# A change to a kernel

A Trainium2 kernel in raw Bass. Each change is traced through the code before it is run; then its result is given, and at the end why.

## The inputs

From the reference program:

~~~python
kernel_name = 'mk_seq_preln_d1_jaxref_r8_4e3b61'
~~~

The reference program's inputs, by name, type and shape:

~~~text
L0_attn_in_seq: float32 [16, 256, 128]
L0_attn_t_k: float32 [128, 128]
L0_attn_t_v: float32 [128, 128]
L0_attn_t_q: float32 [128, 128]
L0_attn_W1: float32 [32, 128]
L0_attn_b1: float32 [32]
L0_attn_W2: float32 [128, 32]
L0_attn_b2: float32 [128]
L0_ffn_attn_norm_w: float32 [128]
L0_ffn_ffn_norm_w: float32 [128]
L0_ffn_qkv_w: float32 [128, 1536]
L0_ffn_qkv_b: float32 [1536]
L0_ffn_proj_w: float32 [1024, 128]
L0_ffn_proj_b: float32 [128]
L0_ffn_attn_sink: float32 [16]
L0_ffn_gate_w: float32 [128, 32]
L0_ffn_gate_b: float32 [32]
L0_ffn_W_up: float32 [32, 128, 256]
L0_ffn_W_down: float32 [32, 128, 128]
~~~

## The kernel

This version passes the check below. Parts that the changes do not touch are left out, as marked.

~~~python
from contextlib import ExitStack
import concourse.bass as bass
import concourse.mybir as mybir
F32 = mybir.dt.float32
BF16 = mybir.dt.bfloat16
I32 = mybir.dt.int32
U32 = mybir.dt.uint32
ALU = mybir.AluOpType
ACT = mybir.ActivationFunctionType
AX = mybir.AxisListType
P = 128
SEQS, TOK, D = 16, 256, 128
TPS = TOK // P
TILES = SEQS * TPS
HID = 32
LR = 0.001
GRAD_SCALE = -LR * 2.0 / (TOK * D)
HEADS, KV, DH = 16, 4, 64
PAIRS = HEADS // 2
HALF = DH // 2
QKV = (HEADS + 2 * KV) * DH
UNITS = 12
CHUNKS = 3 * TPS
EXPERTS, TOPK, DFF = 32, 4, 128
EPS = 1e-5
TINY = 1e-30
INV_SQRT_2PI = 0.3989422804014327
REGION = SEQS * TOK + P
MAX_TILES = 160
GROUP = 4
GROUPS = MAX_TILES // GROUP
TAIL = MAX_TILES - SEQS * TOK * TOPK // P
ROWS = EXPERTS * REGION + TAIL * P
def tiles(ap):
    return ap.rearrange("p (t d) -> p t d", t=TPS)
def hold(eng, sem, value, held):
    eng.wait_ge(sem, value)
    eng.sem_inc(held, 1)
def after(eng, sem, value):
    if not isinstance(value, int) or value > 0:
        eng.wait_ge(sem, value)
def pair_heads(p):
    g2, j = p // 4, p % 4
    return (2 * g2) * 4 + j, (2 * g2 + 1) * 4 + j
def unit(u):
    j, kind = u // 3, u % 3
    if kind < 2:
        p = 2 * j + kind
        return [p], True, slice(2 * p, 2 * p + 2)
    return [2 * j, 2 * j + 1], False, slice(4 * j, 4 * j + 4)
def program(nc, a, out):
    with ExitStack() as ctx:
        def sb(name, shape, dt=F32):
            return ctx.enter_context(nc.sbuf_tensor(name, shape, dt))
        m = {"nc": nc, "a": a, "out": out}
        m["x"] = sb("x_all", [P, TILES, D])
        m["ident"] = sb("ident_sb", [P, P])
# ... lines 58 to 60 left out
        m["before"] = sb("before_bf", [P, P], BF16)
# ... lines 62 to 66 left out
        m["norms"] = sb("norms_sb", [P, 2])
# ... lines 68 to 72 left out
        m["masksum"] = sb("masksum", [P, EXPERTS], BF16)
# ... lines 74 to 76 left out
        m["slots"] = sb("slots_all", [P, TILES, TOPK])
# ... lines 78 to 82 left out
        m["xs"] = nc.dram_tensor("expert_rows", [ROWS, D], F32, kind="Internal").ap()
        m["ys"] = nc.dram_tensor("expert_out", [MAX_TILES * P, D], F32, kind="Internal").ap()
        for n in ("attn_loaded", "moe_loaded", "tail_zeroed"):
            m[n] = ctx.enter_context(nc.semaphore(n))
# ... lines 87 to 91 left out
ATTN_LOADS, MOE_LOADS = 4, 2
def prepare(m):
    nc, a = m["nc"], m["a"]
    with ExitStack() as ctx:
        def sb(name, shape, dt=F32):
            return ctx.enter_context(nc.sbuf_tensor(name, shape, dt))
        def sem(name):
            return ctx.enter_context(nc.semaphore(name))
        NB = QKV + D + EXPERTS
# ... lines 101 to 131 left out
        def _(sp):
            for dst, src in small + [(m["gate"][:], a["gate"])]:
                sp.dma_start(dst, src).then_inc(loaded, 16)
            for dst, src in attn:
                sp.dma_start(dst, src).then_inc(m["attn_loaded"], 16)
            for dst, src in moe:
                sp.dma_start(dst, src).then_inc(m["moe_loaded"], 16)
            sp.wait_ge(filled, 1)
            for j in range(TAIL):
                row = EXPERTS * REGION + j * P
                sp.dma_start(m["xs"][row:row + P, :], m["zeros"][:]).then_inc(m["tail_zeroed"], 16)
            sp.wait_ge(loaded, 16 * (len(small) + 1))
        @block.gpsimd
        def _(pool):
            nc.gpsimd.memset(m["zeros"][:], 0.0).then_inc(filled, 1)
            nc.gpsimd.memset(m["neghalf"][:], -0.5)
            nc.gpsimd.memset(m["ones_bf"][:], 1.0)
            nc.gpsimd.memset(m["masksum"][:], 0.0)
# ... lines 150 to 152 left out
            def step(ins):
                n[0] += 1
                ins.then_inc(step_done, 1)
                v.wait_ge(step_done, n[0])
            v.wait_ge(loaded, 16 * (len(small) + 1))
            V.tensor_copy(m["ident_bf"][:], m["ident"][:])
            V.tensor_copy(m["before"][:], before_f[:])
# ... lines 160 to 170 left out
                step(V.tensor_scalar(pick[:], part[:], m["ident"][0:3, r:r + 1], None, ALU.mult))
                step(V.tensor_tensor(m["bias3"][:], m["bias3"][:], pick[:], ALU.add))
                src, dst = dst, src
def layers(m):
    nc, x, ident = m["nc"], m["x"], m["ident"]
    fast, fast2, b1 = m["fast"], m["fast2"], m["b1"]
    with ExitStack() as ctx:
        def sb(name, shape, dt=F32):
            return ctx.enter_context(nc.sbuf_tensor("l_" + name, shape, dt))
        def ps(name):
            return ctx.enter_context(nc.psum_tensor("l_" + name, [P, 512], F32))
# ... lines 182 to 195 left out
        qT = sb("qT", [P, 2, PAIRS, TOK])
        kpad = sb("kpad", [P, 2, 2, 2, TOK])
        vv = sb("vv", [P, 2, TPS, KV * DH])
        mx, nm, es, sums, rec = (sb(n, [P, 2, 4]) for n in "mx nm es sums rec".split())
        prob, probT = sb("prob", [P, 2, 512]), sb("probT", [P, 2, 512])
        yT = sb("yT", [P, 2, PAIRS, TOK])
        xx, x2, x2sq, h2 = (sb(n, [P, TPS, D]) for n in "xx x2 x2sq h2".split())
        ss, h2T = sb("ss", [P, TPS]), sb("h2T", [P, TOK])
        glog, top, idx = sb("glog", [P, TPS, EXPERTS]), sb("top", [P, TPS, 8]), sb("idx", [P, TPS, 8], U32)
        idxf, ntop, wsum = sb("idxf", [P, TPS, 8]), sb("ntop", [P, TPS]), sb("wsum", [P, TPS])
        wexp, wrec = sb("wexp", [P, TPS, TOPK]), sb("wrec", [P, TPS])
        hot, prod = sb("hot", [P, TPS, TOPK, EXPERTS]), sb("prod", [P, TPS, TOPK, EXPERTS])
        picked, place = sb("picked", [P, TPS, EXPERTS], BF16), sb("place", [P, TPS, EXPERTS])
        slotf, slot = sb("slotf", [P, TPS, TOPK]), sb("slot", [P, TPS * TOPK], U32)
        score = [ps(f"score{i}") for i in range(3)]
        turned = [ps(f"turned{i}") for i in range(2)]
        side_q, side_f, side_g = ps("side_q"), ps("side_f"), ps("side_g")
        names = (
            "ready stat0 rs0 xn xT_ps xT z_ps zT a_ps aT az_ps a_tok z expo gelu tanh slope apdf sloped "
            "rT_ps rT hr_ps h r dh_ps da g_ps w out_ps x1 "
            "stat small norms hn hn_ps hT qkv_ps cos sin added qk_ps qk_out v_out "
            "s_ps mx nm es_in exped den rec normed t_ps probT y_ps yT "
            "proj_ps xx x2 ss rms2 h2 h2_ps h2T gate_ps glog top w_in wexp wrec idx idxf hot picked rank_ps "
            "place prod slotf slot sent x_sum held_v held_p").split()
        s = {n: ctx.enter_context(nc.semaphore("l_" + n)) for n in names}
        block = ctx.enter_context(nc.Block())
        FIRST, LAST = 4, SEQS - 3
        def live(k):
            return not isinstance(k, int) or 0 <= k < SEQS
        def run(eng, iteration):
            for n in range(FIRST):
                iteration(n, n % 2)
            with eng.Fori(0, (LAST + 1 - FIRST) // 2) as j:
                for par in range(2):
                    iteration(j * 2 + (FIRST + par), par)
            for n in range(LAST + 1, SEQS + 4):
                iteration(n, n % 2)
        def tile_of(q, t):
            return bass.ds(q * TPS + t, 1)
        def at_unit(n, par, u):
            A, p = n - 3, (par + 1) % 2
            if u >= UNITS:
                A, p, u = A + 1, 1 - p, u - UNITS
            elif u < 0:
                A, p, u = A - 1, 1 - p, u + UNITS
            return A, p, u, A * UNITS + (u + 1)
        @block.tensor
        def _(pe):
            mm, tr = nc.tensor.matmul, nc.tensor.transpose
            def bias(dst, c0, c1):
                mm(dst, m["ones_bf"][0:3, :], m["bias3"][:, c0:c1], start=True, stop=False)
# ... lines 247 to 268 left out
            def turn_probs(n, par, u):
                A, ap, u, done = at_unit(n, par, u)
                if not live(A):
                    return
                after(pe, s["yT"], done - 2)
                pe.wait_ge(s["normed"], done)
                for k in range(4):
                    ins = tr(turned[u % 2][:, k * P:(k + 1) * P], prob[:, u % 2, k * P:(k + 1) * P], ident[:])
                ins.then_inc(s["t_ps"], 1)
# ... lines 278 to 294 left out
            def x_turn(n, par):
                F = n
                if not live(F):
                    return
                after(pe, s["hT"], n - 1)
                pe.wait_ge(s["xn"], F * TPS + TPS)
                for t in range(TPS):
                    ins = tr(side_f[:, t * P:(t + 1) * P], xn[:, t, :], ident[:])
                ins.then_inc(s["xT_ps"], 1)
            def z_products(n, par):
                F, O = n, n - 1
                if not (live(F) or live(O)):
                    return
                if live(F):
                    pe.wait_ge(s["xT"], F + 1)
                    ins = mm(side_f[:, 0:TOK], m["tkT"][:], xnT[:, par, :], start=True, stop=True)
                else:
                    pe.wait_ge(s["hT"], O)
                if live(O):
                    ins = mm(side_f[:, TOK:], m["tqT"][:], xnT[:, 1 - par, :], start=True, stop=True)
                ins.then_inc(s["z_ps"], 1)
            def a_products(n, par):
                F, O = n, n - 1
                if not (live(F) or live(O)):
                    return
                pe.wait_ge(s["zT"], n + 1)
                after(pe, s["w"], 3 * n)
                if live(F):
                    ins = mm(side_f[0:HID, 0:TOK], fast[:, 0:HID], zT[:, 0, :], start=True, stop=True)
                if live(O):
                    ins = mm(side_f[0:HID, TOK:], fast[:, 0:HID], zT[:, 1, :], start=True, stop=True)
                ins.then_inc(s["a_ps"], 1)
            def z_rows(n, par):
                F = n
                if not live(F):
                    return
                pe.wait_ge(s["aT"], n + 1)
                for t in range(TPS):
                    mm(side_f[:, P + t * P:P + (t + 1) * P], xnT[:, par, t * P:(t + 1) * P], m["tkT"][:],
                       start=True, stop=True)
                for t in range(TPS):
                    ins = tr(side_f[:, t * HID:(t + 1) * HID], aT[:, 0, t * P:(t + 1) * P], ident[0:HID, 0:HID])
                ins.then_inc(s["az_ps"], 1)
            def residual_cols(n, par):
                F = n
                if not live(F):
                    return
                pe.wait_ge(s["a_tok"], F + 1)
                pe.wait_ge(s["z"], F + 1)
                mm(side_f[:, 0:TOK], dkvT[:], xnT[:, par, :], start=True, stop=False)
                pe.wait_ge(s["gelu"], n + 1)
                mm(side_f[:, 0:TOK], fast2[:], hT2[:, 0, :], start=False, stop=True).then_inc(s["rT_ps"], 1)
            def residual_rows(n, par):
                F = n
# ... lines 349 to 359 left out
            def hidden_grad(n, par):
                F = n
                if not live(F):
                    return
                pe.wait_ge(s["h"], F + 1)
                pe.wait_ge(s["r"], F + 1)
                for t in range(TPS):
                    ins = mm(side_f[:, t * HID:(t + 1) * HID], rT[:, t * P:(t + 1) * P], fast[:, HID:],
                             start=True, stop=True)
                ins.then_inc(s["dh_ps"], 1)
            def output(n, par):
                O = n - 1
                if not live(O):
                    return
                after(pe, s["da"], n + 1 if live(n) else 0)
                if not live(n):
                    pe.wait_ge(s["gelu"], n + 1)
                for t in range(TPS):
                    dst, tok = side_f[:, t * P:(t + 1) * P], slice(t * P, (t + 1) * P)
                    mm(dst, xnT[:, 1 - par, tok], m["tqT"][:], start=True, stop=False)
                    ins = mm(dst, hT2[:, 1, tok], fast2[:], start=False, stop=True)
                ins.then_inc(s["out_ps"], 1)
            def gradients(n, par):
                F, B = n, n - 4
                if not live(F):
                    return
                pe.wait_ge(s["da"], F + 1)
                after(pe, s["place"], 3 * (B + 1))
                for t in range(TPS):
                    mm(side_g[:, HID:2 * HID], r[:, t, :], h[:, t, 0:HID], start=(t == 0), stop=(t == TPS - 1))
                for t in range(TPS):
                    mm(side_g[0:HID + 1, P:2 * P], h[:, t, :], r[:, t, :], start=(t == 0), stop=(t == TPS - 1))
                for t in range(TPS):
                    mm(side_g[:, 0:HID], z[:, t, :], da[:, t, :], start=(t == 0), stop=(t == TPS - 1))
                for t in range(TPS):
                    ins = mm(side_g[0:HID, 2 * P:2 * P + 1], da[:, t, :], h[:, t, HID:HID + 1],
                             start=(t == 0), stop=(t == TPS - 1))
                ins.then_inc(s["g_ps"], 1)
            def norm_turn(n, par):
                O = n - 1
                if not live(O):
                    return
                pe.wait_ge(s["x1"], O + 1)
                pe.wait_ge(s["hn"], O * TPS + TPS)
                for t in range(TPS):
                    ins = tr(side_f[:, t * P:(t + 1) * P], hn[:, t, :], ident[:])
                ins.then_inc(s["hn_ps"], 1)
            def qkv(n, par, c):
                N = n - 2
                if not live(N):
                    return
                t, part = c % 2, (2, 0, 1)[c // 2]
                if c == 0:
                    pe.wait_ge(s["hT"], N + 1)
                after(pe, s["qk_out"], N * CHUNKS + c)
                bias(side_q[:], part * 512, (part + 1) * 512)
                mm(side_q[:], hT[:, t * P:(t + 1) * P], m["wqkv"][:, part * 512:(part + 1) * 512],
                   start=False, stop=True).then_inc(s["qkv_ps"], 1)
            def qk_turn(n, par, c):
                N = n - 2
                if not live(N):
                    return
                if c < 2:
                    pe.wait_ge(s["v_out"], N * TPS + c + 1)
                pe.wait_ge(s["added"], N * CHUNKS + c + 1)
                for k in range(2 if c < 2 else 4):
                    ins = tr(side_q[:, k * P:(k + 1) * P], t_cos[:, k * P:(k + 1) * P], ident[:])
                ins.then_inc(s["qk_ps"], 1)
            def project(n, par, t):
                B = n - 4
                cols = slice(t * P, (t + 1) * P)
                bias(side_g[:, cols], QKV, QKV + D)
                for p in range(PAIRS):
                    ins = mm(side_g[:, cols], yT[:, par, p, cols], m["wproj"][:, p, :], start=False,
                             stop=(p == PAIRS - 1))
                ins.then_inc(s["proj_ps"], 1)
            def project_second(n, par):
                B = n - 4
                if not live(B):
                    return
                after(pe, s["w"], 3 * (n if live(n - 1) else 0))
                pe.wait_ge(s["yT"], B * UNITS + UNITS - 1)
                project(n, par, 1)
            def project_first(n, par):
                B = n - 4
                if not live(B):
                    return
                pe.wait_ge(s["yT"], B * UNITS + UNITS)
                project(n, par, 0)
            def h2_turn(n, par):
                B = n - 4
                if not live(B):
                    return
                pe.wait_ge(s["h2"], B * TPS + TPS)
                for t in range(TPS):
                    ins = tr(side_g[:, t * P:(t + 1) * P], h2[:, t, :], ident[:])
                ins.then_inc(s["h2_ps"], 1)
            def gate(n, par):
                B = n - 4
                if not live(B):
                    return
                pe.wait_ge(s["h2T"], B + 1)
                for t in range(TPS):
                    cols = slice(t * EXPERTS, (t + 1) * EXPERTS)
                    bias(side_g[:, cols], QKV + D, QKV + D + EXPERTS)
                    ins = mm(side_g[:, cols], h2T[:, t * P:(t + 1) * P], m["gate"][:], start=False, stop=True)
                ins.then_inc(s["gate_ps"], 1)
            def ranks(n, par):
                B = n - 4
                if not live(B):
                    return
                pe.wait_ge(s["picked"], B * TPS + TPS)
                for t in range(TPS):
                    cols = slice(t * EXPERTS, (t + 1) * EXPERTS)
                    mm(side_g[:, cols], m["ones_bf"][:], m["masksum"][:], start=True, stop=False)
                    if t == 1:
                        mm(side_g[:, cols], m["ones_bf"][:], picked[:, 0, :], start=False, stop=False)
                    ins = mm(side_g[:, cols], m["before"][:], picked[:, t, :], start=False, stop=True)
                ins.then_inc(s["rank_ps"], 1)
# ... lines 479 to 481 left out
            def iteration(n, par):
                for u in range(UNITS):
                    scores(n, par, u + 2)
                    if u % 2 == 0:
                        qkv(n, par, u // 2)
                    values(n, par, u - 1)
                    if u % 2 == 1:
                        qk_turn(n, par, u // 2)
                    for stage in side.get(u, []):
                        stage(n, par)
                    turn_probs(n, par, u)
            pe.wait_ge(s["ready"], 4)
            pe.wait_ge(m["attn_loaded"], ATTN_LOADS * 16)
            run(pe, iteration)
        @block.vector
        def _(v):
            V = nc.vector
            def softmax(n, par, u):
                A, ap, u0, done = at_unit(n, par, u)
                A1, ap1, u1, done1 = at_unit(n, par, u + 1)
                if live(A):
                    cols = unit(u0)[2]
                    b, w = u0 % 2, cols.stop - cols.start
                    v.wait_ge(s["exped"], done)
                    V.tensor_tensor(sums[:, b, 0:w], sums[:, b, 0:w], es[:, b, 0:w], ALU.add).then_inc(s["den"], 1)
                if live(A1):
                    cols1 = unit(u1)[2]
                    b1_, w1 = u1 % 2, cols1.stop - cols1.start
                    sink = m["negsink"][:, cols1]
                    v.wait_ge(s["s_ps"], done1)
                    V.tensor_reduce(mx[:, b1_, 0:w1], score[u1 % 3][:].rearrange("p (h k) -> p h k", h=w1), AX.X,
                                    ALU.max).then_inc(s["mx"], 1)
                if live(A):
                    v.wait_ge(s["den"], done)
                    V.reciprocal(rec[:, b, 0:w], sums[:, b, 0:w]).then_inc(s["rec"], 1)
                if live(A1):
                    v.wait_ge(s["mx"], done1)
                    V.scalar_tensor_tensor(out=nm[:, b1_, 0:w1], in0=mx[:, b1_, 0:w1], scalar=-0.125, in1=sink,
                                           op0=ALU.mult, op1=ALU.min).then_inc(s["nm"], 1)
                if live(A):
                    v.wait_ge(s["rec"], done)
                    k = 512 // w
                    for j in range(w):
                        ins = V.tensor_scalar(prob[:, b, j * k:(j + 1) * k], prob[:, b, j * k:(j + 1) * k],
                                              rec[:, b, j:j + 1], None, ALU.mult)
                    ins.then_inc(s["normed"], 1)
                if live(A1):
                    v.wait_ge(s["nm"], done1)
                    V.tensor_tensor(es[:, b1_, 0:w1], nm[:, b1_, 0:w1], sink, ALU.subtract).then_inc(s["es_in"], 1)
            def x_norm(n, par):
                F = n + 1
                if not live(F):
                    return
                after(v, s["xT_ps"], F)
                for t in range(TPS):
                    V.tensor_scalar(xn[:, t, :], x[:, tile_of(F, t), :].squeeze(1), mv0[:, tile_of(F, t), 0],
                                    rstd0[:, tile_of(F, t)], ALU.subtract, ALU.mult).then_inc(s["xn"], 1)
            def a_bias(n, par):
                F, O = n, n - 1
                if not (live(F) or live(O)):
                    return
                lo, hi = (0 if live(F) else TOK), (512 if live(O) else TOK)
                v.wait_ge(s["a_ps"], n + 1)
                V.tensor_scalar(aT[:].rearrange("p a t -> p (a t)")[:, lo:hi], side_f[0:HID, lo:hi], b1[:], TINY,
                                ALU.add, ALU.add).then_inc(s["aT"], 1)
            def a_rows(n, par):
                F = n
                if not live(F):
                    return
                v.wait_ge(s["az_ps"], F + 1)
                V.tensor_copy(a_tok[:], tiles(side_f[:, 0:TPS * HID])).then_inc(s["a_tok"], 1)
                V.tensor_copy(z[:], tiles(side_f[:, P:P + TOK])).then_inc(s["z"], 1)
                v.wait_ge(s["a_tok"], F + 1)
                V.scalar_tensor_tensor(out=expo[:], in0=a_tok[:], scalar=0.25, in1=a_tok[:],
                                       op0=ALU.mult, op1=ALU.mult).then_inc(s["expo"], 1)
                V.reciprocal(inv[:], a_tok[:]).then_inc(s["slope"], 1)
            def slope_pdf(n, par):
                F = n
# ... lines 560 to 571 left out
            def slope_cdf(n, par):
                F = n
                if not live(F):
                    return
                v.wait_ge(s["hr_ps"], F + 1)
                V.tensor_copy(h[:], tiles(side_f[:, 0:TPS * (HID + 1)])).then_inc(s["h"], 1)
                V.tensor_copy(r[:], tiles(side_f[:, P:P + TOK])).then_inc(s["r"], 1)
                v.wait_ge(s["h"], F + 1)
                V.tensor_tensor(cdf[:], inv[:], h[:, :, 0:HID], ALU.mult).then_inc(s["slope"], 1)
                v.wait_ge(s["apdf"], F + 1)
                v.wait_ge(s["slope"], 6 * F + 6)
                V.tensor_tensor(cdf[:], cdf[:], apdf[:], ALU.add).then_inc(s["sloped"], 1)
            def hidden_grad(n, par):
                F = n
                if not live(F):
                    return
                v.wait_ge(s["sloped"], F + 1)
                v.wait_ge(s["dh_ps"], F + 1)
                V.tensor_tensor(da[:], tiles(side_f[:, 0:TPS * HID]), cdf[:], ALU.mult).then_inc(s["da"], 1)
            def output(n, par):
                O = n - 1
# ... lines 593 to 603 left out
            def normed_rows(n, par):
                O = n - 1
                if not live(O):
                    return
                v.wait_ge(s["norms"], O + 1)
                for t in range(TPS):
                    V.tensor_scalar(hn[:, t, :], x[:, tile_of(O, t), :].squeeze(1), mv[:, t, 0:1], rms[:, t:t + 1],
                                    ALU.subtract, ALU.mult).then_inc(s["hn"], 1)
            def update(n, par):
                F = n - 1
                if not live(F):
                    return
                v.wait_ge(s["g_ps"], F + 1)
                V.scalar_tensor_tensor(out=fast[:], in0=side_g[:, 0:2 * HID], scalar=GRAD_SCALE, in1=fast[:],
                                       op0=ALU.mult, op1=ALU.add).then_inc(s["w"], 1)
                V.scalar_tensor_tensor(out=fast2[:], in0=side_g[0:HID + 1, P:2 * P], scalar=GRAD_SCALE,
                                       in1=fast2[:], op0=ALU.mult, op1=ALU.add).then_inc(s["w"], 1)
                V.scalar_tensor_tensor(out=b1[:], in0=side_g[0:HID, 2 * P:2 * P + 1], scalar=GRAD_SCALE,
                                       in1=b1[:], op0=ALU.mult, op1=ALU.add).then_inc(s["w"], 1)
            def rope(n, par, c):
                N = n - 2
# ... lines 625 to 638 left out
            def attended(n, par):
                B = n - 4
# ... lines 641 to 643 left out
                for t in range(TPS):
                    V.tensor_scalar(xx[:, t, :], x[:, tile_of(B, t), :].squeeze(1), mean_all[:, tile_of(B, t)],
                                    rs_all[:, tile_of(B, t)], ALU.subtract, ALU.mult).then_inc(s["xx"], 1)
                v.wait_ge(s["xx"], TPS * B + TPS)
                v.wait_ge(s["proj_ps"], TPS * B + TPS)
                V.tensor_tensor(x2[:], tiles(side_g[:, 0:TOK]), xx[:], ALU.add).then_inc(s["x2"], 1)
                v.wait_ge(s["x2"], B + 1)
                for t in range(TPS):
                    V.tensor_tensor_reduce(out=x2sq[:, t, :], in0=x2[:, t, :], in1=x2[:, t, :], scale=1.0,
                                           scalar=0.0, op0=ALU.mult, op1=ALU.add,
                                           accum_out=ss[:, t:t + 1]).then_inc(s["ss"], 1)
            def h2_rows(n, par):
                B = n - 4
                if not live(B):
                    return
                after(v, s["sent"], B * (TPS * TOPK * 16))
                v.wait_ge(s["rms2"], 2 * B + 2)
                for t in range(TPS):
                    V.tensor_scalar(h2[:, t, :], x2[:, t, :], ss[:, t:t + 1], None, ALU.mult).then_inc(s["h2"], 1)
            def pick(n, par):
                B = n - 4
                if not live(B):
                    return
                v.wait_ge(s["gate_ps"], B + 1)
                V.tensor_copy(glog[:], side_g[:, 0:TPS * EXPERTS].rearrange("p (t e) -> p t e", t=TPS)) \
                    .then_inc(s["glog"], 1)
                hold(v, s["glog"], B + 1, s["held_v"])
                for t in range(TPS):
                    V.max(top[:, t, :], glog[:, t, :]).then_inc(s["top"], 1)
                v.wait_ge(s["top"], TPS * B + TPS)
                V.tensor_scalar(ntop[:], top[:, :, 0], -1.0, None, ALU.mult).then_inc(s["w_in"], 1)
                for t in range(TPS):
                    V.max_index(idx[:, t, :], top[:, t, :], glog[:, t, :]).then_inc(s["idx"], 1)
            def one_hot(n, par):
                B = n - 4
# ... lines 679 to 683 left out
                for t in range(TPS):
                    V.tensor_tensor(hot[:, t], m["iota_e"][:, None, :].broadcast_to([P, TOPK, EXPERTS]),
                                    idxf[:, t, 0:TOPK][:, :, None].broadcast_to([P, TOPK, EXPERTS]), ALU.is_equal) \
                        .then_inc(s["hot"], 1)
                v.wait_ge(s["hot"], TPS * B + TPS)
                with nc.allow_low_precision("sums of four 0/1 values, exact in bfloat16"):
                    for t in range(TPS):
                        V.tensor_reduce(picked[:, t, :], hot[:, t].rearrange("p k e -> p e k"), AX.X, ALU.add) \
                            .then_inc(s["picked"], 1)
            def places(n, par):
                B = n - 4
                if not live(B):
                    return
                v.wait_ge(s["rank_ps"], B + 1)
                V.tensor_tensor(place[:], side_g[:, 0:TPS * EXPERTS].rearrange("p (t e) -> p t e", t=TPS),
                                m["base_e"][:, None, :].broadcast_to([P, TPS, EXPERTS]), ALU.add) \
                    .then_inc(s["place"], 1)
                for t in range(TPS):
                    v.wait_ge(s["place"], 3 * B + 1 + t)
                    V.tensor_tensor(m["masksum"][:], m["masksum"][:], picked[:, t, :], ALU.add) \
                        .then_inc(s["place"], 1)
                for t in range(TPS):
                    V.tensor_tensor(prod[:, t], hot[:, t], place[:, t, :][:, None, :]
                                    .broadcast_to([P, TOPK, EXPERTS]), ALU.mult).then_inc(s["prod"], 1)
                v.wait_ge(s["prod"], TPS * B + TPS)
                V.tensor_reduce(slotf[:], prod[:], AX.X, ALU.add).then_inc(s["slotf"], 1)
                v.wait_ge(s["slotf"], B + 1)
                V.tensor_copy(m["slots"][:, bass.ds(B * TPS, TPS), :], slotf[:])
                V.tensor_copy(slot[:].rearrange("p (t k) -> p t k", t=TPS), slotf[:]).then_inc(s["slot"], 1)
                v.wait_ge(s["wexp"], TPS * B + TPS)
                V.reciprocal(wrec[:], wsum[:]).then_inc(s["wrec"], 1)
                v.wait_ge(s["wrec"], B + 1)
                V.tensor_tensor(m["weights"][:, bass.ds(B * TPS, TPS), :], wexp[:],
                                wrec[:, :, None].broadcast_to([P, TPS, TOPK]), ALU.mult)
            side = {0: [update], 2: [a_bias], 3: [attended, a_rows], 4: [h2_rows], 5: [slope_pdf],
                    6: [slope_cdf], 7: [hidden_grad, pick], 8: [one_hot], 9: [output], 10: [normed_rows, places],
                    11: [x_norm]}
            def iteration(n, par):
                for u in range(UNITS):
                    softmax(n, par, u)
                    if u % 2 == 0:
                        rope(n, par, u // 2)
                    for stage in side.get(u, []):
                        stage(n, par)
            V.memset(hT2[HID:HID + 1, :, :], 1.0).then_inc(s["ready"], 1)
# ... lines 729 to 738 left out
        def _(act):
            A_ = nc.scalar
# ... lines 741 to 755 left out
            def take_probs(n, par, u):
                A, ap, u, done = at_unit(n, par, u)
                if not live(A):
                    return
                act.wait_ge(s["t_ps"], done)
                after(act, s["y_ps"], done - 2)
                A_.copy(probT[:, u % 2, :], turned[u % 2][:]).then_inc(s["probT"], 1)
            def take_y(n, par, u):
                A, ap, u, done = at_unit(n, par, u)
                if not live(A):
                    return
                pairs, second, _ = unit(u)
                act.wait_ge(s["y_ps"], done)
                if second:
                    A_.copy(yT[:, ap, pairs[0], P:TOK], turned[u % 2][:, 0:P]).then_inc(s["yT"], 1)
                else:
                    A_.copy(yT[:, ap, pairs[0]:pairs[0] + 2, 0:P],
                            turned[u % 2][:, 0:2 * P].rearrange("p (k t) -> p k t", k=2)).then_inc(s["yT"], 1)
            def xT_out(n, par):
                if not live(n):
                    return
                act.wait_ge(s["xT_ps"], n + 1)
                A_.copy(xnT[:, par, :], side_f[:, 0:TOK]).then_inc(s["xT"], 1)
            def zT_out(n, par):
                F, O = n, n - 1
                if not (live(F) or live(O)):
                    return
                lo, hi = (0 if live(F) else 1), (2 if live(O) else 1)
                act.wait_ge(s["z_ps"], n + 1)
                A_.copy(zT[:, lo:hi, :], side_f[:].rearrange("p (a t) -> p a t", a=2)[:, lo:hi, :]) \
                    .then_inc(s["zT"], 1)
            def gelus(n, par):
                F, O = n, n - 1
                if not (live(F) or live(O)):
                    return
                lo, hi = (0 if live(F) else 1), (2 if live(O) else 1)
                act.wait_ge(s["aT"], n + 1)
                A_.activation(hT2[0:HID, lo:hi, :], aT[:, lo:hi, :], ACT.Gelu).then_inc(s["gelu"], 1)
                if live(F):
                    act.wait_ge(s["expo"], F + 1)
                    A_.activation(tanh[:], expo[:], ACT.Tanh).then_inc(s["tanh"], 1)
            def rT_out(n, par):
                if not live(n):
                    return
                act.wait_ge(s["rT_ps"], n + 1)
                A_.copy(rT[:], side_f[:, 0:TOK]).then_inc(s["rT"], 1)
            def hT_out(n, par):
                O = n - 1
                if not live(O):
                    return
                after(act, s["qkv_ps"], O * CHUNKS)
                act.wait_ge(s["hn_ps"], O + 1)
                A_.activation(hT[:], side_f[:, 0:TOK], ACT.Copy, scale=m["norms"][:, 0:1]).then_inc(s["hT"], 1)
            def v_out(n, par, c):
                N = n - 2
                if not live(N):
                    return
                act.wait_ge(s["sin"], 2 * (N * CHUNKS + c) + 2)
                after(act, s["y_ps"], (N - 1) * UNITS)
                A_.copy(vv[:, par, c, :], side_q[:, KV * DH:2 * KV * DH]).then_inc(s["v_out"], 1)
            def qk_out(n, par, c):
                N = n - 2
# ... lines 818 to 831 left out
            def h2T_out(n, par):
                B = n - 4
                if not live(B):
                    return
                act.wait_ge(s["h2_ps"], B + 1)
                A_.activation(h2T[:], side_g[:, 0:TOK], ACT.Copy, scale=m["norms"][:, 1:2]).then_inc(s["h2T"], 1)
            def weights(n, par):
                B = n - 4
                if not live(B):
                    return
                act.wait_ge(s["w_in"], B + 1)
                for t in range(TPS):
                    A_.activation(wexp[:, t, :], top[:, t, 0:TOPK], ACT.Exp, bias=ntop[:, t:t + 1],
                                  accum_out=wsum[:, t:t + 1]).then_inc(s["wexp"], 1)
            side = {0: [xT_out], 1: [zT_out], 4: [gelus], 5: [rT_out, h2T_out], 8: [weights], 11: [hT_out]}
            def iteration(n, par):
                for u in range(UNITS):
                    take_probs(n, par, u - 1)
                    take_y(n, par, u - 2)
                    exps(n, par, u + 1)
                    if u in (0, 2):
                        v_out(n, par, u // 2)
                    if u % 2 == 1:
                        qk_out(n, par, u // 2)
                    for stage in side.get(u, []):
                        stage(n, par)
# ... lines 858 to 860 left out
        def _(pool):
            g = nc.gpsimd
            def rope_add(n, par, c):
                N = n - 2
                if not live(N):
                    return
                w = (4 if c < 2 else 8) * DH
                pool.wait_ge(s["sin"], 2 * (N * CHUNKS + c) + 2)
                g.tensor_tensor(t_cos[:, 0:w], t_cos[:, 0:w], t_sin[:, 0:w], ALU.add).then_inc(s["added"], 1)
            def norms(n, par):
                O = n - 1
# ... lines 872 to 875 left out
                g.tensor_copy(mean_all[:, bass.ds(O * TPS, TPS)], mv[:, :, 0])
                pool.wait_ge(s["small"], O * 6 + 1)
                g.tensor_tensor(rs[:], rs[:], m["neghalf"][:, 0:TPS], ALU.pow).then_inc(s["small"], 1)
                pool.wait_ge(s["small"], O * 6 + 2)
                g.tensor_tensor(sq[:], rs[:], rs[:], ALU.mult).then_inc(s["small"], 1)
                g.tensor_copy(rs_all[:, bass.ds(O * TPS, TPS)], rs[:])
                pool.wait_ge(s["small"], O * 6 + 3)
                g.tensor_tensor(sq[:], sq[:], mv[:, :, 1], ALU.mult).then_inc(s["small"], 1)
                hold(pool, s["small"], O * 6 + 4, s["held_p"])
                g.tensor_scalar(sq[:], sq[:], EPS, None, ALU.add).then_inc(s["small"], 1)
                pool.wait_ge(s["small"], O * 6 + 5)
                g.tensor_tensor(sq[:], sq[:], m["neghalf"][:, 0:TPS], ALU.pow).then_inc(s["small"], 1)
                pool.wait_ge(s["small"], O * 6 + 6)
                g.tensor_tensor(rms[:], sq[:], rs[:], ALU.mult).then_inc(s["norms"], 1)
            def rms2(n, par):
                B = n - 4
                if not live(B):
                    return
                hold(pool, s["ss"], B * 2 + 2, s["held_p"])
                g.tensor_scalar(ss[:], ss[:], 1.0 / D, EPS, ALU.mult, ALU.add).then_inc(s["rms2"], 1)
                pool.wait_ge(s["rms2"], 2 * B + 1)
                g.tensor_tensor(ss[:], ss[:], m["neghalf"][:, 0:TPS], ALU.pow).then_inc(s["rms2"], 1)
                xt = x[:, bass.ds(B * TPS, TPS), :]
                g.tensor_tensor(xt, xt, x2[:], ALU.add).then_inc(s["x_sum"], 1)
            def send(n, par):
                B = n - 4
                if not live(B):
                    return
                pool.wait_ge(s["h2"], TPS * B + TPS)
                hold(pool, s["slot"], B + 1, s["held_p"])
                for t in range(TPS):
                    for k in range(TOPK):
                        g.indirect_dma_start(m["xs"], bass.IndirectOffsetOnAxis(
                            ap=slot[:, t * TOPK + k:t * TOPK + k + 1], axis=0), h2[:, t, :], None) \
                            .then_inc(s["sent"], 16)
            side = {3: [rms2], 9: [norms], 11: [send]}
            def iteration(n, par):
                for u in range(UNITS):
                    if u % 2 == 0:
                        rope_add(n, par, u // 2)
                    for stage in side.get(u, []):
                        stage(n, par)
            g.memset(kpad[:], 0.0).then_inc(s["ready"], 1)
            pool.wait_ge(s["stat0"], 2 * TILES)
            g.tensor_scalar(rstd0[:], mv0[:, :, 1], EPS, None, ALU.add).then_inc(s["rs0"], 1)
            pool.wait_ge(s["rs0"], 1)
            g.tensor_tensor(rstd0[:], rstd0[:], m["neghalf"][:], ALU.pow).then_inc(s["rs0"], 1)
            pool.wait_ge(s["rs0"], 2)
            g.memset(rs[:], 0.0).then_inc(s["ready"], 1)
            run(pool, iteration)
            pool.wait_ge(s["sent"], SEQS * TPS * TOPK * 16)
def experts(m):
    nc, ident = m["nc"], m["ident"]
    with ExitStack() as ctx:
        def sb(name, shape, dt=F32):
            return ctx.enter_context(nc.sbuf_tensor(name, shape, dt))
        def sem(name):
            return ctx.enter_context(nc.semaphore("e_" + name))
# ... lines 934 to 944 left out
        turn, place = sb("turn", [P, 2, TILES, TOPK]), sb("e_place", [P, TILES, TOPK])
# ... lines 946 to 948 left out
        p_xy = [ctx.enter_context(nc.psum_tensor(f"e_xy{b}", [P, 512], F32)) for b in range(2)]
        p_h = [ctx.enter_context(nc.psum_tensor(f"e_h{b}", [P, 512], F32)) for b in range(2)]
        p_up = [ctx.enter_context(nc.psum_tensor(f"e_up{b}", [P, GROUP, 2 * DFF], F32)) for b in range(2)]
# ... lines 952 to 956 left out
        N = GROUPS // 2
        @block.sync
        def _(sp):
# ... lines 960 to 962 left out
            with sp.Fori(0, EXPERTS) as e:
                r = sp.value_load(pad_t[0:1, bass.ds(e, 1)], min_val=0, max_val=ROWS - P)
                sp.dma_start(m["xs"][bass.ds(r, P), :], zeros[:]).then_inc(s["padded"], 16)
            sp.wait_ge(s["padded"], EXPERTS * 16)
            sp.wait_ge(m["tail_zeroed"], TAIL * 16)
            def load(g, b):
                for j in range(GROUP):
                    r = sp.value_load(row_t[0:1, bass.ds(g * GROUP + j, 1)], min_val=0, max_val=ROWS - P)
                    sp.dma_start(xt[:, b, j, :], m["xs"][bass.ds(r, P), :]).then_inc(arrived[b], 16)
            load(0, 0)
            load(1, 1)
# ... lines 974 to 979 left out
        @block.gpsimd
        def _(pool):
            nc.gpsimd.memset(place[:], 0.0)
            nc.gpsimd.memset(upto[:], 1.0).then_inc(s["step"], 1)
            pool.wait_ge(s["step"], 1)
            nc.gpsimd.affine_select(out=upto[:], in_=upto[:], compare_op=ALU.is_ge, fill=0.0, base=0,
                                    pattern=[[1, EXPERTS], [-1, EXPERTS]], channel_multiplier=0).then_inc(s["init"], 1)
            g = nc.gpsimd
            pool.wait_ge(s["planned"], 1)
            for e in range(1, EXPERTS):
                g.tensor_scalar(turn[:, e % 2], m["slots"][:], float(e * REGION), jump[:, e - 1:e], ALU.is_ge,
                                ALU.mult).then_inc(s["place"], 1)
                pool.wait_ge(s["place"], 2 * e - 1)
                g.tensor_tensor(place[:], place[:], turn[:, e % 2], ALU.add).then_inc(s["place"], 1)
                pool.wait_ge(s["place"], 2 * e)
            g.tensor_tensor(m["slots"][:], m["slots"][:], place[:], ALU.add)
        @block.vector
        def _(v):
            V = nc.vector
            n_ = [1]
            def step(ins):
                n_[0] += 1
                ins.then_inc(s["step"], 1)
                v.wait_ge(s["step"], n_[0])
# ... lines 1004 to 1039 left out
        def _(act_):
            A = nc.scalar
            act_.wait_ge(s["planned"], 1)
            act_.sem_inc(s["used"], 2)
            with act_.Fori(0, N) as n:
                for b in range(2):
                    act_.wait_ge(s["xT_ps"], 2 * n + b + 1)
                    A.activation(xT[:, b], p_xy[b][:].rearrange("p (j t) -> p j t", j=GROUP), ACT.Copy,
                                 scale=m["norms"][:, 1:2]).then_inc(s["xT"], 1)
                for b in range(2):
                    act_.wait_ge(s["up_ps"], 2 * n + b + 1)
# ... lines 1051 to 1093 left out
def combine(m):
    nc, x = m["nc"], m["x"]
    BUFS = 4
    with ExitStack() as ctx:
        def sb(name, shape, dt=F32):
            return ctx.enter_context(nc.sbuf_tensor(name, shape, dt))
        def sem(name):
            return ctx.enter_context(nc.semaphore("c_" + name))
# ... lines 1102 to 1108 left out
        @block.gpsimd
        def _(pool):
            pool.wait_ge(ready, 1)
            for t in range(TILES):
                b = t % BUFS
                if t >= BUFS:
                    pool.wait_ge(part, TOPK * (t - BUFS + 1))
                for k in range(TOPK):
                    nc.gpsimd.indirect_dma_start(rows[:, b, k, :], None, m["ys"], bass.IndirectOffsetOnAxis(
                        ap=idx[:, t * TOPK + k:t * TOPK + k + 1], axis=0)).then_inc(gathered[b], 16)
        @block.vector
        def _(v):
            V = nc.vector
            V.tensor_copy(idx[:].rearrange("p (t k) -> p t k", t=TILES), m["slots"][:]).then_inc(ready, 1)
            with v.Fori(0, TILES // BUFS) as n:
                for b in range(BUFS):
                    v.wait_ge(gathered[b], (n + 1) * (TOPK * 16))
                    v.wait_ge(written[b], n * 16 + 16)
                    t = n * BUFS + b
                    for k in range(TOPK):
                        base = x[:, bass.ds(t, 1), :].squeeze(1) if k == 0 else acc[:, b, :]
                        if k:
                            v.wait_ge(part, n * (BUFS * TOPK) + b * TOPK + k)
                        V.scalar_tensor_tensor(out=acc[:, b, :], in0=rows[:, b, k, :],
                                               scalar=m["weights"][:, bass.ds(t, 1), k], in1=base,
                                               op0=ALU.mult, op1=ALU.add).then_inc(part, 1)
        @block.sync
        def _(sp):
            for b in range(BUFS):
                sp.sem_inc(written[b], 16)
            out = m["out"]
            with sp.Fori(0, TILES // BUFS) as n:
                for b in range(BUFS):
                    sp.wait_ge(part, n * (BUFS * TOPK) + (b + 1) * TOPK)
                    sp.dma_start(out[bass.ds((n * BUFS + b) * P, P), :], acc[:, b, :]).then_inc(written[b], 16)
            for b in range(BUFS):
                sp.wait_ge(written[b], (TILES // BUFS + 1) * 16)
# ... lines 1146 to 1149 left out
    split = np.concatenate([np.arange(0, DH, 2), np.arange(1, DH, 2)])
# ... lines 1151 to 1176 left out
def kernel(**inputs):
    import numpy as np
    import concourse.bacc as bacc
    from concourse.bass_utils import run_bass_kernel_spmd
    nc = bacc.Bacc("TRN2", target_bir_lowering=False, num_devices=1)
    arrays = {"in_" + k: np.ascontiguousarray(v) for k, v in _layout(inputs).items()}
    a = {k[3:]: nc.dram_tensor(k, v.shape, mybir.dt.from_np(v.dtype), kind="ExternalInput").ap()
         for k, v in arrays.items()}
    out = nc.dram_tensor("out_x", [SEQS * TOK, D], F32, kind="ExternalOutput").ap()
    program(nc, a, out)
    r = run_bass_kernel_spmd(nc, [arrays], core_ids=[0])
    return r.results[0]["out_x"].reshape(SEQS, TOK, D)
~~~

## The check

Each version is built for the chip and then run in the instruction-level simulator with its race detector on. The run must end, and the outputs must be finite and agree with the reference within bounds. A version can fail by a data race, a semaphore race, a deadlock, NaN or inf, wrong values, a read of memory that it has not written, or a refusal by the build. The simulator fills memory that was never written with NaN and refuses most reads of bytes that still belong to an earlier tile. The race detector takes semaphore waits and drains, with what follows from them, as order. Queue order serves between TensorE's matmuls and transposes, except in the row-tile case below; on another engine it does not order a compute instruction's write after an earlier compute instruction's read, whatever the distance. It also counts as data races, when nothing orders them, two engines on one PSUM bank and 32-partition quadrant, reads included; two matmuls from different row tiles of one tiling mode into one bank and quadrant; and two Pool instructions in which different Q7 cores both read or both write the same 16 partitions, the cores being counted from each operand's start partition. A wait on an engine's compute instruction covers its earlier compute instructions. Most reads of SBUF or PSUM bytes last written under another tensor's name are refused, padding included.

## Change 1, to the kernel above

~~~diff
--- before.py
+++ after.py
@@ -199,7 +199,8 @@
         mx, nm, es, sums, rec = (sb(n, [P, 2, 4]) for n in "mx nm es sums rec".split())
         prob, probT = sb("prob", [P, 2, 512]), sb("probT", [P, 2, 512])
         yT = sb("yT", [P, 2, PAIRS, TOK])
-        xx, x2, x2sq, h2 = (sb(n, [P, TPS, D]) for n in "xx x2 x2sq h2".split())
+        xx, x2, x2sq = (sb(n, [P, TPS, D]) for n in "xx x2 x2sq".split())
+        h2 = sb("h2", [P, 2, TPS, D])
         ss, h2T = sb("ss", [P, TPS]), sb("h2T", [P, TOK])
         glog, top, idx = sb("glog", [P, TPS, EXPERTS]), sb("top", [P, TPS, 8]), sb("idx", [P, TPS, 8], U32)
         idxf, ntop, wsum = sb("idxf", [P, TPS, 8]), sb("ntop", [P, TPS]), sb("wsum", [P, TPS])
@@ -216,10 +217,10 @@
             "stat small norms hn hn_ps hT qkv_ps cos sin added qk_ps qk_out v_out "
             "s_ps mx nm es_in exped den rec normed t_ps probT y_ps yT "
             "proj_ps xx x2 ss rms2 h2 h2_ps h2T gate_ps glog top w_in wexp wrec idx idxf hot picked rank_ps "
-            "place prod slotf slot sent x_sum held_v held_p").split()
+            "place prod masksum slotf slot sent x_sum held_v held_p").split()
         s = {n: ctx.enter_context(nc.semaphore("l_" + n)) for n in names}
         block = ctx.enter_context(nc.Block())
-        FIRST, LAST = 4, SEQS - 3
+        FIRST, LAST = 6, SEQS - 3
         def live(k):
             return not isinstance(k, int) or 0 <= k < SEQS
         def run(eng, iteration):
@@ -228,7 +229,7 @@
             with eng.Fori(0, (LAST + 1 - FIRST) // 2) as j:
                 for par in range(2):
                     iteration(j * 2 + (FIRST + par), par)
-            for n in range(LAST + 1, SEQS + 4):
+            for n in range(LAST + 1, SEQS + 5):
                 iteration(n, n % 2)
         def tile_of(q, t):
             return bass.ds(q * TPS + t, 1)
@@ -384,7 +385,7 @@
                 if not live(F):
                     return
                 pe.wait_ge(s["da"], F + 1)
-                after(pe, s["place"], 3 * (B + 1))
+                after(pe, s["place"], B + 1)
                 for t in range(TPS):
                     mm(side_g[:, HID:2 * HID], r[:, t, :], h[:, t, 0:HID], start=(t == 0), stop=(t == TPS - 1))
                 for t in range(TPS):
@@ -452,7 +453,7 @@
                     return
                 pe.wait_ge(s["h2"], B * TPS + TPS)
                 for t in range(TPS):
-                    ins = tr(side_g[:, t * P:(t + 1) * P], h2[:, t, :], ident[:])
+                    ins = tr(side_g[:, t * P:(t + 1) * P], h2[:, par, t, :], ident[:])
                 ins.then_inc(s["h2_ps"], 1)
             def gate(n, par):
                 B = n - 4
@@ -498,7 +499,7 @@
             V = nc.vector
             def softmax(n, par, u):
                 A, ap, u0, done = at_unit(n, par, u)
-                A1, ap1, u1, done1 = at_unit(n, par, u + 1)
+                A1, ap1, u1, done1 = at_unit(n, par, u + 2)
                 if live(A):
                     cols = unit(u0)[2]
                     b, w = u0 % 2, cols.stop - cols.start
@@ -656,10 +657,10 @@
                 B = n - 4
                 if not live(B):
                     return
-                after(v, s["sent"], B * (TPS * TOPK * 16))
+                after(v, s["sent"], (B - 1) * (TPS * TOPK * 16))
                 v.wait_ge(s["rms2"], 2 * B + 2)
                 for t in range(TPS):
-                    V.tensor_scalar(h2[:, t, :], x2[:, t, :], ss[:, t:t + 1], None, ALU.mult).then_inc(s["h2"], 1)
+                    V.tensor_scalar(h2[:, par, t, :], x2[:, t, :], ss[:, t:t + 1], None, ALU.mult).then_inc(s["h2"], 1)
             def pick(n, par):
                 B = n - 4
                 if not live(B):
@@ -698,26 +699,23 @@
                 V.tensor_tensor(place[:], side_g[:, 0:TPS * EXPERTS].rearrange("p (t e) -> p t e", t=TPS),
                                 m["base_e"][:, None, :].broadcast_to([P, TPS, EXPERTS]), ALU.add) \
                     .then_inc(s["place"], 1)
-                for t in range(TPS):
-                    v.wait_ge(s["place"], 3 * B + 1 + t)
-                    V.tensor_tensor(m["masksum"][:], m["masksum"][:], picked[:, t, :], ALU.add) \
-                        .then_inc(s["place"], 1)
-                for t in range(TPS):
-                    V.tensor_tensor(prod[:, t], hot[:, t], place[:, t, :][:, None, :]
-                                    .broadcast_to([P, TOPK, EXPERTS]), ALU.mult).then_inc(s["prod"], 1)
-                v.wait_ge(s["prod"], TPS * B + TPS)
-                V.tensor_reduce(slotf[:], prod[:], AX.X, ALU.add).then_inc(s["slotf"], 1)
-                v.wait_ge(s["slotf"], B + 1)
-                V.tensor_copy(m["slots"][:, bass.ds(B * TPS, TPS), :], slotf[:])
-                V.tensor_copy(slot[:].rearrange("p (t k) -> p t k", t=TPS), slotf[:]).then_inc(s["slot"], 1)
                 v.wait_ge(s["wexp"], TPS * B + TPS)
                 V.reciprocal(wrec[:], wsum[:]).then_inc(s["wrec"], 1)
+            def slots(n, par):
+                B = n - 4
+                if not live(B):
+                    return
+                v.wait_ge(s["prod"], B + 1)
+                V.tensor_reduce(slotf[:], prod[:], AX.X, ALU.add).then_inc(s["slotf"], 1)
                 v.wait_ge(s["wrec"], B + 1)
                 V.tensor_tensor(m["weights"][:, bass.ds(B * TPS, TPS), :], wexp[:],
                                 wrec[:, :, None].broadcast_to([P, TPS, TOPK]), ALU.mult)
+                v.wait_ge(s["slotf"], B + 1)
+                V.tensor_copy(slot[:].rearrange("p (t k) -> p t k", t=TPS), slotf[:]).then_inc(s["slot"], 1)
+                V.tensor_copy(m["slots"][:, bass.ds(B * TPS, TPS), :], slotf[:])
             side = {0: [update], 2: [a_bias], 3: [attended, a_rows], 4: [h2_rows], 5: [slope_pdf],
                     6: [slope_cdf], 7: [hidden_grad, pick], 8: [one_hot], 9: [output], 10: [normed_rows, places],
-                    11: [x_norm]}
+                    11: [x_norm, slots]}
             def iteration(n, par):
                 for u in range(UNITS):
                     softmax(n, par, u)
@@ -897,22 +895,35 @@
                 g.tensor_tensor(ss[:], ss[:], m["neghalf"][:, 0:TPS], ALU.pow).then_inc(s["rms2"], 1)
                 xt = x[:, bass.ds(B * TPS, TPS), :]
                 g.tensor_tensor(xt, xt, x2[:], ALU.add).then_inc(s["x_sum"], 1)
-            def send(n, par):
-                B = n - 4
-                if not live(B):
-                    return
-                pool.wait_ge(s["h2"], TPS * B + TPS)
-                hold(pool, s["slot"], B + 1, s["held_p"])
-                for t in range(TPS):
-                    for k in range(TOPK):
-                        g.indirect_dma_start(m["xs"], bass.IndirectOffsetOnAxis(
-                            ap=slot[:, t * TOPK + k:t * TOPK + k + 1], axis=0), h2[:, t, :], None) \
-                            .then_inc(s["sent"], 16)
-            side = {3: [rms2], 9: [norms], 11: [send]}
+            def spread(n, par):
+                B = n - 4
+                if not live(B):
+                    return
+                pool.wait_ge(s["place"], B + 1)
+                g.tensor_tensor(prod[:], hot[:], place[:, :, None, :].broadcast_to([P, TPS, TOPK, EXPERTS]),
+                                ALU.mult).then_inc(s["prod"], 1)
+                for t in range(TPS):
+                    after(pool, s["masksum"], TPS * B + t)
+                    g.tensor_tensor(m["masksum"][:], m["masksum"][:], picked[:, t, :], ALU.add) \
+                        .then_inc(s["masksum"], 1)
+            def send(n, par, i):
+                B = n - 5
+                if not live(B):
+                    return
+                if i == 0:
+                    pool.wait_ge(s["h2"], TPS * B + TPS)
+                    hold(pool, s["slot"], B + 1, s["held_p"])
+                for c in range(2 * i, 2 * i + 2):
+                    t, k = c // TOPK, c % TOPK
+                    g.indirect_dma_start(m["xs"], bass.IndirectOffsetOnAxis(
+                        ap=slot[:, c:c + 1], axis=0), h2[:, 1 - par, t, :], None).then_inc(s["sent"], 16)
+            side = {3: [rms2], 9: [norms], 10: [spread]}
             def iteration(n, par):
                 for u in range(UNITS):
                     if u % 2 == 0:
                         rope_add(n, par, u // 2)
+                    if u < TPS * TOPK // 2:
+                        send(n, par, u)
                     for stage in side.get(u, []):
                         stage(n, par)
             g.memset(kpad[:], 0.0).then_inc(s["ready"], 1)
~~~

### Trace

**Step 1. The diff in order.**
- `h2` becomes `[P, 2, TPS, D]`. `slot` stays one `[P, TPS * TOPK]` buffer.
- A semaphore `masksum` is added. `FIRST` goes from 4 to 6, and the tail runs to n = 20.
- PE `gradients` waits `place` at B+1. `h2_turn` reads `h2[:, par]`.
- V `softmax` prepares unit u+2 instead of u+1 (`mx`, `nm`, `es`, `score` banks).
- V `h2_rows` waits `sent` at (B-1)*128 and writes `h2[:, par]`.
- V `places` loses the `masksum`, `prod` and slot work. A new `slots` runs at u=11.
- Pool gains `spread` at u=10 (`prod`, `masksum`). `send` moves to B = n-5, two DMAs at each of u=0..3.

**Step 2. Loop bounds.** Static trips are n=0..5, the loop makes (14-6)/2 = 4 trips of two, n=6..13, and the tail is n=14..20. In the loop `send` has B=1..8, so treating symbolic values as live is right. At n=20 `send` has B=15, and printed stages with B=n-4 have 16 and return. At n=20 `at_unit` gives A=17, 16 for negative u, or 18 for u of `UNITS` and above, all dead. Sends number 16*8, matching the final `SEQS * TPS * TOPK * 16`. The bounds hold.

**Step 3. Softmax two units ahead.** Unit 0 of sequence 0 is prepared at n=2, u=10 and unit 1 at u=11, both with A dead, in different halves. At n=3, u=0, V handles unit 0 and prepares unit 2 in the same half. Is `es[:, 0]` free? V waits `exped` for unit 0, its add reads `es`, and `den` is waited before the new `es` write. `mx` was consumed by the unit 0 `nm`, waited earlier. `nm` was read by the old `es_in` subtraction and by ACT, both behind `exped`. The last preparation, sequence 15 unit 11, is at n=18, u=9.

For `sums` and `prob`, ACT runs `take_probs(u-1)` before `exps(u+1)`. Its `t_ps` wait follows `normed` of unit u-1, hence the reciprocal too. V's bank read follows `s_ps`.

**Step 4. Can the longer lead deadlock?** V at u now waits for PE's `scores(n, par, u + 2)`, the first call of PE iteration u. That lies behind PE's side stages of u-1. PE's side table and the waits in `scores` and `exps` are left out, so a stage that needs V's iteration u cannot be excluded or shown. `turn_probs(u-1)` needs only V's iteration u-1, which is earlier. The printed lines show no cycle.

**Step 5. `place` count and bank side_g.** `places` now increments `place` once per sequence. `gradients` at n=4 waits 1, at n=10 waits 7, and at n=15 waits 12. That increment is on the instruction that reads `side_g`, so the bank is released correctly. For n=3 the value is 0 and is skipped.

**Step 6. `spread` on Pool.** All its operands are in SBUF. `place[:, :, None, :]` broadcasts over three free dimensions, 2 x 4 x 32, matching `hot` and `prod`. Pool waits `place` B+1, after V's `hot` and `picked`. `prod` reuse: V's reduce of B is completed by its `slotf` wait before the next `place`.

Who holds V's next `picked` write until Pool's two `masksum` adds are done with `picked`? They follow the `prod` increment, so `prod` does not cover them. V's `v.wait_ge(s["rms2"], 2 * B + 2)` at the next u=4 does: it waits on later Pool instructions, and `one_hot` comes at u=8. The same wait carries the `masksum` bytes to PE through `picked`. PE's earlier read of `masksum` precedes `rank_ps`, `place` and then Pool's writes. Pool's chained adds have `after(pool, s["masksum"], TPS * B + t)`: none at B=0, t=0, then 1, and 4 and 5 at B=2.

**Step 7. `slots`.** V waits `prod` B+1, then `wrec`, then `slotf`. Pool reaches `spread` at u=10 needing only V's u=10 work, so no cycle arises. The next `slotf` write follows many waits on later V increments, which cover the final unsignalled copy.

**Step 8. Parity of h2.** V at n writes `h2[:, n % 2]`. `send` at n+1 uses `1 - par`, the same half. V at n+2 rewrites it. PE's read of that half is behind `h2_ps`, `h2T`, `gate_ps` and V's `pick`. The remaining reader is the DMA.

**Step 9. The `sent` count.** Each sequence adds 8*16 = 128. The wait is `after(v, s["sent"], (B - 1) * (TPS * TOPK * 16))`. At n=4 it is -128 and at n=5 it is 0: both skipped. At n=6, B=2, it is 128, meant as "the sends of sequence 0 have landed".

Which increments exist by then? Sequence 0 is sent by Pool at n=5, u=0..3. Sequence 1 is sent at n=6, u=0..3, needing only `h2` 4 and `slot` 2; V raised both by the end of n=5. V's wait is at n=6, u=4. So all 16 DMAs can be in flight on one semaphore, with 256 increments available to a wait for 128.

Does Pool wait for sequence 0's completion before sending sequence 1? `send` waits only `h2` and `slot`. V's path to `slot` 2 contains no positive `sent` wait. Pool's only `sent` wait is at the end of its section in `layers`. The DMA page of the Trainium skill states that a semaphore shared by two DMAs in flight can be filled by the later one's early engine completions, and that two DMAs are not ordered even through the same engine. So 120 increments from sequence 0 plus 8 from sequence 1 satisfy 128.

The old line asked B*128, every send issued so far; the next send needed the `h2` that V wrote afterwards, so the count could not be mixed. At B=8 the new wait is 896, with 1024 possible. The mixing lasts for the whole loop.

**Step 10. What follows for memory.** After a mixed count V writes `h2[:, 0]` at n=6 while a sequence 0 DMA may still read it. `slot` is a second question: at n=5 V rewrites it for sequence 1, with no `sent` wait since sequence 0's sends. V's `prod` wait covers Pool's instructions at n=5, u=0..3, but not DMA completion. If the offsets are read while Pool generates descriptors, that wait suffices; if the read lasts until the DMA completes, this is a data race. The Trainium skill does not say when the offset read ends.

**Step 11. Weighing.** Softmax as far as its waits are printed, `masksum` and `prod` close on printed waits. The `sent` wait at n=6 can be met by increments of different sends on an allowed schedule, and no printed line separates them. It ranks first, as a semaphore race. The data race on `slot`, or on `h2` as its consequence, is the nearest alternative. The forecast is failure by a semaphore race on `sent`.

Verdict before the run: it fails with a semaphore race (chance of passing: 9 in 100).

### Result

The version failed with a data race.

~~~text
RaceCondition: Single-core race (core 0)
WRITE(l_slot) without proper synchronization with prior op READ(l_slot) that updates l_sent to 16, but this WRITE only waited on l_sent >= 0.
Prior Instruction I-8656 :  PL DMACopy out=[dt.float32@expert_rows_set:[[128, 139264], [1, 128]]] in=[dt.float32@l_h2_set:[[512, 128], [1, 128]], dt.uint32@l_slot_set:[[8, 128], [1, 1]], R[Pool_last_index_8654]] queue=qPoolDynamic mode=Copy oob_is_err=True cce_op=AluOpType.bypass single_packet=False ant_dge_precooked=False  update:S[l_sent]+=16
Current Instruction I-4423 : DVE TensorCopy wait:S[l_slotf]>=2 out=[dt.uint32@l_slot_set:[[8, 128], [1, 8]]] in=[dt.float32@l_slotf_set:[[8, 128], [1, 8]]]  update:S[l_slot]++1
~~~

## Trying a fix

Step 10 left this case open. I-8656 is a Pool send that reads offsets in `l_slot` and raises `l_sent` to 16 on completion: the first send of sequence 0, at n=5. I-4423, waiting `l_slotf` >= 2, is V's copy into `slot` for sequence 1, also at n=5. V's `prod` wait covers Pool's issue of the sends, not their completion, and both printed `sent` waits V has passed were skipped (-128, then 0), hence ">= 0". Lowering the count to B-1 in `h2_rows` set this off. The repair must make the `slot` write wait for sequences 0 to B-1. There the count B*128 is exact, and it also orders the sends that step 9 found mixed; a second `slot` buffer would leave those mixed.

~~~diff
--- before.py
+++ after.py
@@ -712,4 +712,5 @@
                                 wrec[:, :, None].broadcast_to([P, TPS, TOPK]), ALU.mult)
                 v.wait_ge(s["slotf"], B + 1)
+                after(v, s["sent"], B * (TPS * TOPK * 16))
                 V.tensor_copy(slot[:].rearrange("p (t k) -> p t k", t=TPS), slotf[:]).then_inc(s["slot"], 1)
                 V.tensor_copy(m["slots"][:, bass.ds(B * TPS, TPS), :], slotf[:])
~~~

The next sends need the `slot` increment behind the new wait, so B*128 is the whole count. The later `h2_rows` wait asks a count already reached; the next sequence's increments come after the counted ones, so mixing there ends. Pool issues the awaited sends at u=0 to 3, needing nothing from V's u=11, so no cycle appears. The main remaining risk is the longer softmax lead against PE stages that are left out. A pass is likely. Chance of passing: 85 in 100.

The patched version passed the check.

The run confirms that the wait for `sent` at B*128 before the `slot` copy removes the reported race, and that no cycle or further race shows in the simulator; the patched version was not run on a chip. It is a cure. It gives up letting one sequence's sends run past the next `slot` write at u=11; the lag, the spread over u=0 to 3 and both `h2` halves stay. The later `sent` wait in `h2_rows` is now redundant.

## Why change 1 failed

The deciding rule comes from the message: the offset read counts as open until the DMA's own `sent` increment. A wait on `prod`, or on a later Pool compute instruction with neither a wait for `sent` nor an explicit drain ahead of it, therefore does not by itself close it.

In the passing kernel, `after(v, s["sent"], B * (TPS * TOPK * 16))` in `h2_rows` at u=4 stood before the slot write at u=10 and guarded both `h2` and `slot`.

Whether a chip would overwrite live offsets is left open here: the DMA page of the Trainium skill has Q7 cores compute the descriptors, and neither the code nor the message shows when the offset read ends.

The trace in hindsight. Step 10 reached the reported pair but left it conditional: "If the offsets are read while Pool generates descriptors, that wait suffices". Step 11 then ranked it second. The only completion signal printed for that DMA's operands is `.then_inc(s["sent"], 16)`, and the check takes semaphore waits and drains as order.

Time order also decided it: the slot write is at n=5, u=11, while the mixed count first matters at n=6, u=4. Step 9 read the old `h2_rows` wait as a guard on `h2` and its count only, without listing `slot` as the other buffer it protected.

Step 9's mixed count follows from the printed code and the DMA page's warning about a shared semaphore, though the run stopped before showing it. The patched version does not have it: at n=6, u=4 the sends of sequence 1 may still add to `sent` uncounted, but they are ordered after the 128 that V waited for at n=5, and likewise on each later trip.

To carry over. When a DMA is deferred and a completion wait relaxed because one operand gained a second buffer, check every other operand of that DMA, its offset list included, against the relaxed count. Treat an operand as in use until the DMA's own semaphore says otherwise, and rank faults by the first trip on which each is met.
